# Transformer layer: rotary attention, then top-4 mixture-of-experts feed-forward, with layer norms

A Trainium2 kernel in raw Bass, and a series of changes to it. Each change is traced through the code, then its result is given.

The kernel normalizes 512 tokens of four batches, runs 64 attention head slots (32 pairs of heads), then routes the tokens and runs 144 feed-forward items, 36 blocks for each of four batches. `run_slots` unrolls the first and last turns of eight slots and loops over the middle, and each engine runs its own `slot` program with look-ahead offsets given by `live`. Operands are split into a high and a low float32r part so that several matmuls add up to near-fp32 products in PSUM. Sync issues the DMAs that swap rotary halves and stack Q and K into the two-buffer `stacks`, scalar makes copies, high parts and exponentials, vector makes maxima and low parts, and gpsimd rotates Q and K and stages weights. Only semaphore counts order the engines, and most thresholds are computed from the slot, pair or item number.

## The inputs

The reference program's inputs, by name, type and shape:

~~~text
L0_attn_x: float32 [4, 512, 128]
L0_attn_ln_gamma: float32 [128]
L0_attn_ln_beta: float32 [128]
L0_attn_w_qkv: float32 [128, 3072]
L0_attn_w_out: float32 [1024, 128]
L0_attn_b_out: float32 [128]
L0_ffn_router_w: float32 [32, 128]
L0_ffn_router_bias: float32 [32]
L0_ffn_gate_w: float32 [32, 128, 128]
L0_ffn_up_w: float32 [32, 128, 128]
L0_ffn_down_w: float32 [32, 128, 128]
L0_ffn_sgate_w: float32 [512, 128]
L0_ffn_sup_w: float32 [512, 128]
L0_ffn_sdown_w: float32 [128, 512]
~~~

## The kernel

This version passes the check below.

~~~python
from contextlib import ExitStack
import numpy as np
import concourse.bass as bass
from concourse import mybir
F32 = mybir.dt.float32
F32R = mybir.dt.float32r
ALU = mybir.AluOpType
ACT = mybir.ActivationFunctionType
AX_X = mybir.AxisListType.X
P = 128
BATCH, SEQ, D = 4, 512, 128
HEADS, HEAD_DIM = 16, 64
TILES = SEQ // P
PAIRS = HEADS // 2
HEAD_SLOTS = BATCH * HEADS
EXPERTS, HIDDEN, TOP_K = 32, 128, 4
SHARED = 4
BLOCKS = EXPERTS + SHARED
ITEMS = BLOCKS * BATCH
EPS = 1e-5
HALF = HEAD_DIM // 2
def positive(eng, sem, value):
    if not isinstance(value, int) or value > 0:
        eng.wait_ge(sem, value)
def at_most(value, limit):
    return min(value, limit) if isinstance(value, int) else value
def run_slots(eng, slot, total, early, late):
    turns = total // 8
    for n in range(-early, 8):
        slot(n // 8, n % 8, lambda k, n=n: 0 <= n + k < total)
    with eng.Fori(1, turns - 1) as h:
        for r in range(8):
            slot(h, r, lambda k: True)
    for n in range(total - 8, total + late):
        slot(n // 8, n % 8, lambda k, n=n: 0 <= n + k < total)
def layer_program(nc, x, gamma, beta, wqkv, wout, bout, rope, router_w, router_b, ffn_w, out):
    with ExitStack() as ctx:
        def sb(name, shape, dt=F32):
            return ctx.enter_context(nc.sbuf_tensor(name, shape, dt))
        def sem(name):
            return ctx.enter_context(nc.semaphore(name))
        psum = ctx.enter_context(nc.psum_tensor("psum", [P, 8, 512], F32))
        ident = sb("ident", [P, P])
        gamma_c = sb("gamma_c", [P, 1])
        beta_c = sb("beta_c", [P, 1])
        eps_c = sb("eps_c", [P, 1])
        ones_c = sb("ones_c", [P, 1])
        bout_row = sb("bout_row", [P, D])
        rbias_row = sb("rbias_row", [P, EXPERTS])
        router_sb = sb("router_sb", [D, EXPERTS])
        rope_sb = sb("rope_sb", [P, 2, 2, SEQ])
        x_tok = sb("x_tok", [P, BATCH * TILES, D])
        normed_tok = sb("normed_tok", [P, BATCH * TILES, D])
        stats = sb("stats", [P, BATCH * TILES, 6])
        mean_var = sb("mean_var", [P, BATCH * TILES, 2])
        std = sb("std", [P, BATCH * TILES, 1])
        xT = sb("xT", [P, BATCH, SEQ])
        xT_hi = sb("xT_hi", [P, BATCH, SEQ], F32R)
        xT_lo = sb("xT_lo", [P, BATCH, SEQ], F32R)
        wqkv_raw = sb("wqkv_raw", [P, 3, P])
        wqkv_hi = sb("wqkv_hi", [P, 3, P], F32R)
        wqkv_lo = sb("wqkv_lo", [P, 3, P], F32R)
        wout_sb = sb("wout_sb", [P, PAIRS, 2, D])
        qk_flat = sb("qk_flat", [P, 2, SEQ])
        qk_swap = sb("qk_swap", [P, 2, SEQ])
        qk_hi = sb("qk_hi", [P, 2, SEQ], F32R)
        qk_lo = sb("qk_lo", [P, 2, SEQ], F32R)
        stacks = sb("stacks", [P, 2, 2, 3, SEQ], F32R)
        v_flat = sb("v_flat", [P, SEQ])
        v_parts = sb("v_parts", [P, 4, 2, TILES, P], F32R)
        neg_max = sb("neg_max", [P, 4, TILES])
        row_sum = sb("row_sum", [P, 4, TILES])
        inv_sum = sb("inv_sum", [P, 4, TILES])
        probs = sb("probs", [P, 4, TILES, SEQ])
        probsT_hi = sb("probsT_hi", [P, TILES, SEQ], F32R)
        probsT_lo = sb("probsT_lo", [P, TILES, SEQ], F32R)
        headT = sb("headT", [P, 2, SEQ])
        logits = sb("logits", [P, 16, EXPERTS])
        row_stat = sb("row_stat", [P, 4, 16])
        SENT = EXPERTS + 4
        scores_r = sb("scores_r", [P, 16, SENT])
        marked = sb("marked", [P, 16, SENT])
        top8 = sb("top8", [P, 16, 8])
        weights_tok = probs[:, 0, :, :].rearrange("p t (a e) -> p (t a) e", e=P)
        weightsT = sb("weightsT", [P, BATCH, SEQ], F32R)
        ffn_raw = sb("ffn_raw", [P, 2, 3, P])
        ffn_hi = sb("ffn_hi", [P, 2, 3, P], F32R)
        ffn_lo = sb("ffn_lo", [P, 2, 3, P], F32R)
        pick = sb("pick", [P, BLOCKS])
        pick_wide = sb("pick_wide", [P, 2, P], F32R)
        yT = probs[:, 3, :, :]
        silu = probs[:, 1, 0:2, :]
        hidden = probs[:, 1, 2:4, :]
        hidden_w = probs[:, 2, 0:2, :]
        hidden_hi = probsT_hi[:, 0:2, :]
        hidden_lo = probsT_lo[:, 0:2, :]
        x_in = [sem(f"x_in{b}") for b in range(BATCH)]
        consts_in = sem("consts_in")
        ident_step = sem("ident_step")
        eps_set = sem("eps_set")
        back_turned = sem("back_turned")
        summed = sem("summed")
        stats_done = sem("stats_done")
        var_done = sem("var_done")
        std_done = sem("std_done")
        rstd_done = sem("rstd_done")
        normed = sem("normed")
        norm_turned = sem("norm_turned")
        xT_done = sem("xT_done")
        xT_hi_done = sem("xT_hi_done")
        xT_lo_done = sem("xT_lo_done")
        resid_done = sem("resid_done")
        out_done = sem("out_done")
        wqkv_in = sem("wqkv_in")
        wout_in = sem("wout_in")
        wq_staged = [sem(f"wqkv_staged{m}") for m in range(3)]
        wq_step = sem("wq_step")
        q_projected, k_projected, v_projected = sem("q_projected"), sem("k_projected"), sem("v_projected")
        q_flat_done, k_flat_done, v_flat_done = sem("q_flat_done"), sem("k_flat_done"), sem("v_flat_done")
        swapped = [sem("q_swapped"), sem("k_swapped")]
        rope_step = sem("rope_step")
        turned_by = [sem("q_turned_by"), sem("k_turned_by")]
        qk_hi_done = [sem("q_hi_done"), sem("k_hi_done")]
        rotated = [sem("q_rotated"), sem("k_rotated")]
        stacked = [sem("q_stacked"), sem("k_stacked")]
        v_turned = sem("v_turned")
        v_hi_done, v_lo_done = sem("v_hi_done"), sem("v_lo_done")
        scored = sem("scored")
        maxed = sem("maxed")
        exped = sem("exped")
        inverted = sem("inverted")
        probs_turned = sem("probs_turned")
        probsT_hi_done, probsT_lo_done = sem("probsT_hi_done"), sem("probsT_lo_done")
        mixed = sem("mixed")
        headT_done = sem("headT_done")
        head_projected = sem("head_projected")
        y_added = sem("y_added")
        r_logits = sem("r_logits")
        r_step = sem("r_step")
        r_exp = sem("r_exp")
        r_sent = sem("r_sent")
        weights_done = sem("weights_done")
        weights_turned = sem("weights_turned")
        weightsT_copied = sem("weightsT_copied")
        weightsT_done = sem("weightsT_done")
        pick_step = sem("pick_step")
        ffn_in = [sem("ffn_in0"), sem("ffn_in1")]
        ffn_step = sem("ffn_step")
        ffn_staged = sem("ffn_staged")
        gated, upped, spread = sem("gated"), sem("upped"), sem("spread")
        silu_done = sem("silu_done")
        hidden_done = sem("hidden_done")
        hidden_w_done = sem("hidden_w_done")
        hidden_hi_done, hidden_lo_done = sem("hidden_hi_done"), sem("hidden_lo_done")
        downed = sem("downed")
        ffn_y_out = sem("ffn_y_out")
        x_dram = x.rearrange("b (t p) d -> p b t d", p=P)
        out_dram = out.rearrange("b (t p) d -> p b t d", p=P)
        CONSTS = 16 * 7
        block = ctx.enter_context(nc.Block())
        def tiles_of(b):
            return slice(TILES * b, TILES * (b + 1))
        @block.sync
        def _(sp):
            for b in range(BATCH):
                sp.dma_start(x_tok[:, tiles_of(b), :], x_dram[:, b, :, :]).then_inc(x_in[b], 16)
                if b == 0:
                    sp.dma_start(wqkv_raw[:], wqkv[:, 0, :, :]).then_inc(wqkv_in, 16)
                    sp.dma_start(wout_sb[:], wout).then_inc(wout_in, 16)
            sp.dma_start(gamma_c[:], gamma).then_inc(consts_in, 16)
            sp.dma_start(beta_c[:], beta).then_inc(consts_in, 16)
            sp.dma_start(rope_sb[:], rope).then_inc(consts_in, 16)
            sp.dma_start(bout_row[:], bout).then_inc(consts_in, 16)
            sp.dma_start(rbias_row[:], router_b).then_inc(consts_in, 16)
            sp.dma_start(router_sb[:], router_w).then_inc(consts_in, 16)
            sp.dma_start(ffn_raw[:], ffn_w[:, 0:2, :, :]).then_inc(consts_in, 16)
            def value(v):
                if not isinstance(v, int):
                    sp.compute_val(v)
                return v
            def wait_all(*waits):
                for s, v in [(s, value(v)) for s, v in waits]:
                    positive(sp, s, v)
            def swap(m, done, w):
                wait_all((done, w + 1), (rotated[m], w))
                for piece in range(4):
                    src = HALF * piece
                    dst = HALF * (piece ^ 1)
                    sp.dma_start(qk_swap[dst:dst + HALF, m, :], qk_flat[src:src + HALF, m, :])\
                        .then_inc(swapped[m], 16)
            def stack(m, w, buf):
                wait_all((rotated[m], w + 1), (scored, 8 * w - 8))
                for s in range(2):
                    rows = slice(HEAD_DIM * s, HEAD_DIM * (s + 1))
                    top, low = slice(0, HEAD_DIM), slice(HEAD_DIM, P)
                    moves = [(stacks[top, buf, s, m, :], qk_hi), (stacks[low, buf, s, m, :], qk_lo)]
                    if m == 1:
                        moves += [(stacks[top, buf, s, 2, :], qk_lo), (stacks[low, buf, s, 2, :], qk_hi)]
                    for dst, src in moves:
                        sp.dma_start(dst.bitcast(F32), src[rows, m, :].bitcast(F32)).then_inc(stacked[m], 16)
            def slot(h, r, live):
                if r % 2 == 1 and live(5):
                    swap(0, q_flat_done, 4 * h + (r + 5) // 2)
                if r % 2 == 0 and live(4):
                    swap(1, k_flat_done, 4 * h + (r + 4) // 2)
                if r % 2 == 0 and live(2):
                    w, buf = 4 * h + (r + 2) // 2, (r + 2) // 2 % 2
                    stack(0, w, buf)
                    stack(1, w, buf)
                if r == 0 and live(8):
                    nxt = value(h + 1)
                    for m in range(3):
                        sp.wait_ge(wq_staged[m], nxt)
                    sp.dma_start(wqkv_raw[:], wqkv[:, bass.ds(nxt, 1), :, :].rearrange("p a m n -> p (a m) n"))\
                        .then_inc(wqkv_in, 16)
            run_slots(sp, slot, HEAD_SLOTS, 5, 4)
            for par in range(2):
                sp.wait_ge(ffn_staged, par + 1)
                sp.dma_start(ffn_raw[:, par, :, :], ffn_w[:, 2 + par, :, :]).then_inc(ffn_in[par], 16)
            with sp.Fori(1, BLOCKS // 2 - 1) as h:
                for par in range(2):
                    block_no, count = value(2 * h + (2 + par)), value(2 * h + (par + 1))
                    sp.wait_ge(ffn_staged, count)
                    sp.dma_start(ffn_raw[:, par, :, :],
                                 ffn_w[:, bass.ds(block_no, 1), :, :].rearrange("p a m n -> p (a m) n"))\
                        .then_inc(ffn_in[par], 16)
            for b in range(BATCH):
                sp.wait_ge(normed, 2 * BATCH + b + 1)
                sp.dma_start(out_dram[:, b, :, :], normed_tok[:, tiles_of(b), :]).then_inc(out_done, 16)
            sp.wait_ge(out_done, 16 * BATCH)
        @block.tensor
        def _(pe):
            def three(dst, w_hi, w_lo, m_hi, m_lo, start=True, stop=True):
                nc.tensor.matmul(dst, w_lo, m_hi, start=start, stop=False)
                nc.tensor.matmul(dst, w_hi, m_lo, start=False, stop=False)
                return nc.tensor.matmul(dst, w_hi, m_hi, start=False, stop=stop)
            def turn_normed(norm):
                for b in range(BATCH):
                    pe.wait_ge(normed, BATCH * norm + b + 1)
                    for i in range(TILES):
                        mm = nc.tensor.transpose(psum[:, b, i * P:(i + 1) * P], normed_tok[:, TILES * b + i, :], ident[:])
                    mm.then_inc(norm_turned, 1)
            def turn_back(b):
                for i in range(TILES):
                    mm = nc.tensor.transpose(psum[:, 4 + b, i * P:(i + 1) * P], yT[:, b, i * P:(i + 1) * P], ident[:])
                mm.then_inc(back_turned, 1)
            pe.wait_ge(ident_step, 2)
            turn_normed(0)
            pe.wait_ge(xT_lo_done, BATCH)
            def slot(h, r, live):
                t = 8 * h + r
                for q in range(TILES):
                    c = 4 * t + q
                    if live(-2):
                        if q == 0:
                            pe.wait_ge(exped, 4 * (t - 1))
                        positive(pe, probsT_lo_done, c - 8 - 1)
                        for i in range(TILES):
                            mm = nc.tensor.transpose(psum[:, 2 + q % 2, i * P:(i + 1) * P],
                                                     probs[:, (r - 2) % 4, i, q * P:(q + 1) * P], ident[:])
                        mm.then_inc(probs_turned, 1)
                    if live(0):
                        if q == 0 and r % 2 == 0:
                            w = 4 * h + r // 2
                            pe.wait_ge(stacked[0], 64 * w + 64)
                            pe.wait_ge(stacked[1], 128 * w + 128)
                        positive(pe, exped, c - 1)
                        st = stacks[:, r // 2 % 2, r % 2]
                        lhs = st[:, 0, q * P:(q + 1) * P]
                        nc.tensor.matmul(psum[:, q % 2, :], lhs, st[:, 2, :], start=True, stop=False)
                        nc.tensor.matmul(psum[:, q % 2, :], lhs, st[:, 1, :], start=False, stop=True)\
                            .then_inc(scored, 1)
                    back = 2 if q >= 2 else 3
                    if live(-back):
                        j, rr = (q + 2) % 4, (r - back) % 8
                        pe.wait_ge(probsT_lo_done, c - 10 + 1)
                        if j == 0:
                            positive(pe, headT_done, t - back - 1)
                            pair = 4 * h + (r - back) // 2
                            pe.wait_ge(v_lo_done, pair + 1)
                        lhs = v_parts[:, rr // 2, rr % 2, j, :]
                        dst = psum[:, 4 + rr % 2, :]
                        nc.tensor.matmul(dst, lhs, probsT_lo[:, j, :], start=(j == 0), stop=False)
                        nc.tensor.matmul(dst, lhs, probsT_hi[:, j, :], start=False, stop=(j == 3))\
                            .then_inc(mixed, 1)
                    if r % 2 == 1 and live(5):
                        b = (r + 5) // 2 % 4
                        w = 4 * h + (r + 5) // 2
                        if q == 1:
                            positive(pe, v_lo_done, w - 1)
                            positive(pe, k_flat_done, w)
                            pe.wait_ge(wq_staged[0], h + 1 + (r + 5) // 8)
                            three(psum[:, 6, :], wqkv_hi[:, 0, :], wqkv_lo[:, 0, :], xT_hi[:, b, :],
                                  xT_lo[:, b, :]).then_inc(q_projected, 1)
                        if q == 3:
                            pe.wait_ge(q_flat_done, w + 1)
                            pe.wait_ge(wq_staged[1], h + 1 + (r + 5) // 8)
                            three(psum[:, 6, :], wqkv_hi[:, 1, :], wqkv_lo[:, 1, :], xT_hi[:, b, :],
                                  xT_lo[:, b, :]).then_inc(k_projected, 1)
                    if r % 2 == 0 and live(2):
                        b = (r + 2) // 2 % 4
                        w = 4 * h + (r + 2) // 2
                        if q == 1:
                            pe.wait_ge(k_flat_done, at_most(w + 2, PAIRS * BATCH))
                            pe.wait_ge(wq_staged[2], h + 1 + (r + 2) // 8)
                            three(psum[:, 6, :], wqkv_hi[:, 2, :], wqkv_lo[:, 2, :], xT_hi[:, b, :],
                                  xT_lo[:, b, :]).then_inc(v_projected, 1)
                        if q == 3:
                            pe.wait_ge(v_flat_done, w + 1)
                            for i in range(TILES):
                                mm = nc.tensor.transpose(psum[:, 6, i * P:(i + 1) * P],
                                                         v_flat[:, i * P:(i + 1) * P], ident[:])
                            mm.then_inc(v_turned, 1)
                    if q == 3 and live(-3):
                        s = (r - 3) % 2
                        if isinstance(t, int) and t == 3:
                            pe.wait_ge(wout_in, 16)
                        pe.wait_ge(headT_done, t - 3 + 1)
                        positive(pe, y_added, t - 3)
                        weights = wout_sb[:, bass.ds(h + (r - 3) // 8, 1), s, :].rearrange("p a d -> p (a d)")
                        for i in range(TILES):
                            mm = nc.tensor.matmul(psum[:, 7, i * P:(i + 1) * P], headT[:, s, i * P:(i + 1) * P],
                                                  weights, start=True, stop=True)
                        mm.then_inc(head_projected, 1)
            run_slots(pe, slot, HEAD_SLOTS, 5, 4)
            turn_normed(1)
            pe.wait_ge(y_added, HEAD_SLOTS)
            pe.wait_ge(xT_done, 2 * BATCH)
            for n in range(BATCH * TILES):
                mm = nc.tensor.matmul(psum[:, 7, n * EXPERTS:(n + 1) * EXPERTS],
                                      xT[:, n // TILES, (n % TILES) * P:(n % TILES + 1) * P], router_sb[:],
                                      start=True, stop=True)
            mm.then_inc(r_logits, 1)
            pe.wait_ge(weights_done, 1)
            pe.wait_ge(r_sent, 2)
            pe.wait_ge(xT_lo_done, 2 * BATCH)
            for b in range(BATCH):
                for i in range(TILES):
                    mm = nc.tensor.transpose(psum[:, b, i * P:(i + 1) * P], weights_tok[:, TILES * b + i, :],
                                             ident[:])
                mm.then_inc(weights_turned, 1)
            def ffn_slot(h, r, live):
                k, par, b = 8 * h + r, r // 4, r % 4
                if live(0):
                    if b == 0:
                        pe.wait_ge(ffn_staged, 2 * h + par + 1)
                    positive(pe, silu_done, k)
                    three(psum[:, 4, :], ffn_hi[:, par, 0, :], ffn_lo[:, par, 0, :], xT_hi[:, b, :],
                          xT_lo[:, b, :]).then_inc(gated, 1)
                    positive(pe, hidden_done, k)
                    three(psum[:, 5, :], ffn_hi[:, par, 1, :], ffn_lo[:, par, 1, :], xT_hi[:, b, :],
                          xT_lo[:, b, :]).then_inc(upped, 1)
                    if isinstance(k, int) and k < BATCH:
                        pe.wait_ge(weightsT_done, BATCH)
                    positive(pe, hidden_w_done, k)
                    nc.tensor.matmul(psum[:, 6, :], pick_wide[:, par, :], weightsT[:, b, :],
                                     start=True, stop=True).then_inc(spread, 1)
                if live(-2):
                    r2 = (r - 2) % 8
                    par2, b2 = r2 // 4, r2 % 4
                    first = isinstance(k, int) and k - 2 < BATCH
                    last = isinstance(k, int) and k - 2 >= ITEMS - BATCH
                    pe.wait_ge(hidden_lo_done, k - 2 + 1)
                    three(psum[:, b2, :], ffn_hi[:, par2, 2, :], ffn_lo[:, par2, 2, :], hidden_hi[:, r2 % 2, :],
                          hidden_lo[:, r2 % 2, :], start=first, stop=last).then_inc(downed, 1)
            run_slots(pe, ffn_slot, ITEMS, 0, 2)
            pe.wait_ge(hidden_w_done, ITEMS)
            for b in range(BATCH):
                pe.wait_ge(ffn_y_out, b + 1)
                turn_back(b)
        @block.scalar
        def _(act):
            def norm_std(norm):
                for b in range(BATCH):
                    act.wait_ge(var_done, BATCH * norm + b + 1)
                    if norm == 0 and b == 0:
                        act.wait_ge(eps_set, 1)
                    nc.scalar.activation(std[:, tiles_of(b), :], mean_var[:, tiles_of(b), 1:2], ACT.Sqrt,
                                         bias=eps_c[:, 0:1]).then_inc(std_done, 1)
            def high_parts(norm):
                for b in range(BATCH):
                    act.wait_ge(xT_done, BATCH * norm + b + 1)
                    nc.scalar.activation(xT_hi[:, b, :], xT[:, b, :], ACT.Copy).then_inc(xT_hi_done, 1)
            norm_std(0)
            high_parts(0)
            def slot(h, r, live):
                t = 8 * h + r
                for q in range(TILES):
                    c = 4 * t + q
                    if live(-2):
                        act.wait_ge(probs_turned, c - 8 + 1)
                        positive(act, mixed, c - 8 - 3)
                        nc.scalar.activation(probsT_hi[:, q, :], psum[:, 2 + q % 2, :], ACT.Copy)\
                            .then_inc(probsT_hi_done, 1)
                    if live(0):
                        act.wait_ge(maxed, c + 1)
                        if q == 0:
                            positive(act, probs_turned, 4 * t - 12)
                        nc.scalar.activation(probs[:, r % 4, q, :], psum[:, q % 2, :], ACT.Exp,
                                             bias=neg_max[:, r % 4, q:q + 1],
                                             accum_out=row_sum[:, r % 4, q:q + 1]).then_inc(exped, 1)
                    if q == 1 and live(-3):
                        act.wait_ge(mixed, 4 * t - 8)
                        positive(act, head_projected, t - 3 - 1)
                        nc.scalar.activation(headT[:, (r - 3) % 2, :], psum[:, 4 + (r - 3) % 2, :], ACT.Copy)\
                            .then_inc(headT_done, 1)
                    if r % 2 == 1 and q == 2 and live(5):
                        w = 4 * h + (r + 5) // 2
                        act.wait_ge(q_projected, w + 1)
                        positive(act, rotated[0], w)
                        nc.scalar.activation(qk_flat[:, 0, :], psum[:, 6, :], ACT.Copy).then_inc(q_flat_done, 1)
                    if r % 2 == 0 and q == 0 and live(4):
                        w = 4 * h + (r + 4) // 2
                        act.wait_ge(k_projected, w + 1)
                        positive(act, rotated[1], w)
                        nc.scalar.activation(qk_flat[:, 1, :], psum[:, 6, :], ACT.Copy).then_inc(k_flat_done, 1)
                    if r % 2 == 0 and q == 2 and live(2):
                        w = 4 * h + (r + 2) // 2
                        act.wait_ge(v_projected, w + 1)
                        positive(act, v_turned, w)
                        nc.scalar.activation(v_flat[:], psum[:, 6, :], ACT.Copy).then_inc(v_flat_done, 1)
                    for m, when in ((0, r % 2 == 0 and q == 3 and live(4)), (1, r % 2 == 1 and q == 1 and live(3))):
                        if when:
                            w = 4 * h + (r + 4 - m) // 2
                            act.wait_ge(turned_by[m], w + 1)
                            positive(act, stacked[m], (64 + 64 * m) * w)
                            nc.scalar.activation(qk_hi[:, m, :], qk_flat[:, m, :], ACT.Copy)\
                                .then_inc(qk_hi_done[m], 1)
                    if r % 2 == 1 and q == 0 and live(1):
                        w, buf = 4 * h + (r + 1) // 2, (r + 1) // 2 % 4
                        act.wait_ge(v_turned, w + 1)
                        positive(act, mixed, 8 * w - 24)
                        nc.scalar.activation(
                            v_parts[:, buf, :, :, 0:HEAD_DIM].rearrange("p s i d -> p i s d"),
                            psum[:, 6, :].rearrange("p (i s d) -> p i s d", i=TILES, s=2),
                            ACT.Copy).then_inc(v_hi_done, 1)
            run_slots(act, slot, HEAD_SLOTS, 5, 4)
            norm_std(1)
            for b in range(BATCH):
                act.wait_ge(norm_turned, BATCH + b + 1)
                nc.scalar.activation(xT[:, b, :], psum[:, b, :], ACT.Copy).then_inc(xT_done, 1)
            high_parts(1)
            act.wait_ge(r_step, 3)
            nc.scalar.activation(scores_r[:, :, 0:EXPERTS], logits[:], ACT.Exp).then_inc(r_exp, 1)
            for b in range(BATCH):
                act.wait_ge(weights_turned, b + 1)
                nc.scalar.activation(weightsT[:, b, :], psum[:, b, :], ACT.Copy).then_inc(weightsT_copied, 1)
            def ffn_slot(h, r, live):
                k = 8 * h + r
                if live(0):
                    act.wait_ge(gated, k + 1)
                    positive(act, hidden_done, k - 1)
                    nc.scalar.activation(silu[:, r % 2, :], psum[:, 4, :], ACT.Silu).then_inc(silu_done, 1)
                if live(-1):
                    act.wait_ge(hidden_w_done, k)
                    positive(act, downed, k - 2)
                    nc.scalar.activation(hidden_hi[:, (r - 1) % 2, :], hidden_w[:, (r - 1) % 2, :], ACT.Copy)\
                        .then_inc(hidden_hi_done, 1)
            run_slots(act, ffn_slot, ITEMS, 0, 1)
            for b in range(BATCH):
                act.wait_ge(downed, ITEMS - BATCH + b + 1)
                nc.scalar.activation(yT[:, b, :], psum[:, b, :], ACT.Copy).then_inc(ffn_y_out, 1)
            norm_std(2)
        @block.vector
        def _(dve):
            def norm_stats(norm, b):
                for n in range(TILES * b, TILES * (b + 1)):
                    ins = nc.vector.bn_stats(stats[:, n, :], x_tok[:, n, :])
                ins.then_inc(stats_done, 1)
                dve.wait_ge(stats_done, BATCH * norm + b + 1)
                for n in range(TILES * b, TILES * (b + 1)):
                    ins = nc.vector.bn_aggr(mean_var[:, n, :], stats[:, n, :])
                ins.then_inc(var_done, 1)
            def norm_apply(norm, b):
                dve.wait_ge(std_done, BATCH * norm + b + 1)
                nc.vector.reciprocal(std[:, tiles_of(b), :], std[:, tiles_of(b), :]).then_inc(rstd_done, 1)
                dve.wait_ge(rstd_done, BATCH * norm + b + 1)
                for n in range(TILES * b, TILES * (b + 1)):
                    ins = nc.vector.tensor_scalar(normed_tok[:, n, :], x_tok[:, n, :],
                                                  mean_var[:, n, 0:1], std[:, n, :], ALU.subtract, ALU.mult)
                ins.then_inc(normed, 1)
            def add_back(b):
                dve.wait_ge(back_turned, b + 1)
                nc.vector.tensor_tensor(x_tok[:, tiles_of(b), :],
                                        psum[:, 4 + b, :].rearrange("p (i d) -> p i d", i=TILES),
                                        normed_tok[:, tiles_of(b), :], ALU.add).then_inc(summed, 1)
                dve.wait_ge(summed, b + 1)
            nc.vector.memset(eps_c[:], EPS).then_inc(eps_set, 1)
            for b in range(BATCH):
                dve.wait_ge(x_in[b], 16)
                norm_stats(0, b)
            for b in range(BATCH):
                norm_apply(0, b)
            dve.wait_ge(consts_in, CONSTS)
            for b in range(BATCH):
                dve.wait_ge(norm_turned, b + 1)
                nc.vector.tensor_scalar(xT[:, b, :], psum[:, b, :], gamma_c[:, 0:1], beta_c[:, 0:1],
                                        ALU.mult, ALU.add).then_inc(xT_done, 1)
            for b in range(BATCH):
                dve.wait_ge(xT_hi_done, b + 1)
                nc.vector.tensor_tensor(xT_lo[:, b, :], xT[:, b, :], xT_hi[:, b, :].bitcast(F32),
                                        ALU.subtract).then_inc(xT_lo_done, 1)
            def slot(h, r, live):
                t = 8 * h + r
                for q in range(TILES):
                    c = 4 * t + q
                    if live(0):
                        dve.wait_ge(scored, c + 1)
                        if q == 0:
                            positive(dve, exped, 4 * t - 12)
                        nc.vector.tensor_reduce(neg_max[:, r % 4, q:q + 1], psum[:, q % 2, :], AX_X, ALU.max,
                                                negate=True).then_inc(maxed, 1)
                    if live(-2):
                        dve.wait_ge(probsT_hi_done, c - 8 + 1)
                        nc.vector.tensor_tensor(probsT_lo[:, q, :], psum[:, 2 + q % 2, :],
                                                probsT_hi[:, q, :].bitcast(F32), ALU.subtract)\
                            .then_inc(probsT_lo_done, 1)
                    if q == 0 and live(-1):
                        dve.wait_ge(exped, 4 * t)
                        positive(dve, y_added, t - 4)
                        nc.vector.reciprocal(inv_sum[:, (r - 1) % 4, :], row_sum[:, (r - 1) % 4, :])\
                            .then_inc(inverted, 1)
                    if q == 0 and r % 2 == 1 and live(1):
                        w, buf = 4 * h + (r + 1) // 2, (r + 1) // 2 % 4
                        dve.wait_ge(v_hi_done, w + 1)
                        for s in range(2):
                            ins = nc.vector.tensor_tensor(
                                v_parts[:, buf, s, :, HEAD_DIM:P],
                                psum[:, 6, :].rearrange("p (i s d) -> p i s d", i=TILES, s=2)[:, :, s, :],
                                v_parts[:, buf, s, :, 0:HEAD_DIM].bitcast(F32), ALU.subtract)
                        ins.then_inc(v_lo_done, 1)
                    if q == 1 and live(-4):
                        b = (r - 4) // 2 % 4
                        dve.wait_ge(head_projected, t - 3)
                        positive(dve, y_added, t - 4)
                        if isinstance(t, int) and t == 4:
                            dve.wait_ge(resid_done, 1)
                        for i in range(TILES):
                            n = TILES * b + i
                            ins = nc.vector.scalar_tensor_tensor(
                                x_tok[:, n, :], psum[:, 7, i * P:(i + 1) * P], inv_sum[:, (r - 4) % 4, i:i + 1],
                                x_tok[:, n, :], ALU.mult, ALU.add)
                        ins.then_inc(y_added, 1)
            run_slots(dve, slot, HEAD_SLOTS, 5, 4)
            dve.wait_ge(y_added, HEAD_SLOTS)
            for b in range(BATCH):
                norm_stats(1, b)
            for b in range(BATCH):
                norm_apply(1, b)
            for b in range(BATCH):
                dve.wait_ge(xT_hi_done, BATCH + b + 1)
                nc.vector.tensor_tensor(xT_lo[:, b, :], xT[:, b, :], xT_hi[:, b, :].bitcast(F32),
                                        ALU.subtract).then_inc(xT_lo_done, 1)
            step = [0]
            def chain(ins):
                step[0] += 1
                ins.then_inc(r_step, 1)
                dve.wait_ge(r_step, step[0])
            def wide(v):
                return v.rearrange("p (n a) -> p n a", a=1).broadcast_to([P, 16, EXPERTS])
            best, total = row_stat[:, 0, :], row_stat[:, 1, :]
            dve.wait_ge(r_logits, 1)
            chain(nc.vector.tensor_tensor(logits[:], psum[:, 7, :].rearrange("p (n e) -> p n e", e=EXPERTS),
                                          rbias_row[:].rearrange("p (a e) -> p a e", a=1)
                                          .broadcast_to([P, 16, EXPERTS]), ALU.add))
            chain(nc.vector.tensor_reduce(best, logits[:], AX_X, ALU.max))
            chain(nc.vector.tensor_tensor(logits[:], logits[:], wide(best), ALU.subtract))
            dve.wait_ge(r_exp, 1)
            dve.wait_ge(r_sent, 1)
            soft = scores_r[:, :, 0:EXPERTS]
            chain(nc.vector.tensor_reduce(total, soft, AX_X, ALU.add))
            chain(nc.vector.reciprocal(total, total))
            chain(nc.vector.tensor_tensor(soft, soft, wide(total), ALU.mult))
            for n in range(16):
                ins = nc.vector.max(top8[:, n, :], scores_r[:, n, 0:EXPERTS])
            chain(ins)
            chain(nc.vector.memset(top8[:, :, TOP_K:8], -1.0))
            for n in range(16):
                ins = nc.vector.match_replace(marked[:, n, :], top8[:, n, :], scores_r[:, n, :], -2.0)
            chain(ins)
            chosen = weights_tok[:, :, 0:EXPERTS]
            chain(nc.vector.scalar_tensor_tensor(chosen, marked[:, :, 0:EXPERTS], -2.0, soft,
                                                 ALU.is_equal, ALU.mult))
            chain(nc.vector.tensor_reduce(total, chosen, AX_X, ALU.add))
            chain(nc.vector.tensor_scalar(total, total, 1e-12, None, ALU.max))
            chain(nc.vector.reciprocal(total, total))
            chain(nc.vector.tensor_tensor(chosen, chosen, wide(total), ALU.mult))
            nc.vector.tensor_copy(weights_tok[:, :, EXPERTS:2 * EXPERTS], chosen).then_inc(weights_done, 1)
            lo_rows = slice(EXPERTS, 2 * EXPERTS)
            for b in range(BATCH):
                dve.wait_ge(weightsT_copied, b + 1)
                nc.vector.tensor_tensor(weightsT[lo_rows, b, :], psum[lo_rows, b, :],
                                        weightsT[lo_rows, b, :].bitcast(F32), ALU.subtract)\
                    .then_inc(weightsT_done, 1)
            def ffn_slot(h, r, live):
                k = 8 * h + r
                if live(0):
                    dve.wait_ge(silu_done, k + 1)
                    dve.wait_ge(upped, k + 1)
                    nc.vector.tensor_tensor(hidden[:, r % 2, :], psum[:, 5, :], silu[:, r % 2, :], ALU.mult)\
                        .then_inc(hidden_done, 1)
                    dve.wait_ge(spread, k + 1)
                    dve.wait_ge(hidden_done, k + 1)
                    positive(dve, hidden_lo_done, k - 1)
                    nc.vector.tensor_tensor(hidden_w[:, r % 2, :], psum[:, 6, :], hidden[:, r % 2, :], ALU.mult)\
                        .then_inc(hidden_w_done, 1)
            run_slots(dve, ffn_slot, ITEMS, 0, 0)
            for b in range(BATCH):
                add_back(b)
                norm_stats(2, b)
            for b in range(BATCH):
                norm_apply(2, b)
        @block.gpsimd
        def _(pool):
            nc.gpsimd.memset(ident[:], 0.0).then_inc(ident_step, 1)
            pool.wait_ge(ident_step, 1)
            nc.gpsimd.affine_select(out=ident[:], in_=ident[:], compare_op=ALU.not_equal, fill=1.0, base=0,
                                    pattern=[[-1, P]], channel_multiplier=1).then_inc(ident_step, 1)
            picks = [0]
            def pick_chain(ins):
                picks[0] += 1
                ins.then_inc(pick_step, 1)
                pool.wait_ge(pick_step, picks[0])
            pick_chain(nc.gpsimd.memset(pick[:], 0.0))
            for first in (0, EXPERTS):
                pick_chain(nc.gpsimd.affine_select(out=pick[:, 0:EXPERTS], in_=pick[:, 0:EXPERTS],
                                                   compare_op=ALU.not_equal, fill=1.0, base=-first,
                                                   pattern=[[-1, EXPERTS]], channel_multiplier=1))
            pick_chain(nc.gpsimd.affine_select(out=pick[:, EXPERTS:BLOCKS], in_=pick[:, EXPERTS:BLOCKS],
                                               compare_op=ALU.not_equal, fill=1.0, base=-2 * EXPERTS,
                                               pattern=[[0, SHARED]], channel_multiplier=1))
            nc.gpsimd.memset(scores_r[:, :, EXPERTS:SENT], -1.0).then_inc(r_sent, 1)
            pick_chain(nc.gpsimd.memset(ones_c[:], 1.0))
            rope_n, wq_n, ffn_n = [0], [0], [0]
            def split(hi, lo, raw, step, base, beside=None):
                one = ones_c[:, 0:1]
                if len(raw.shape) == 3:
                    one = one.rearrange("p (a b) -> p a b", a=1)
                nc.gpsimd.tensor_tensor(hi, raw, one.broadcast_to(list(raw.shape)), ALU.mult).then_inc(step, 1)
                if beside:
                    beside()
                pool.wait_ge(step, base + 1)
                return nc.gpsimd.tensor_tensor(lo, raw, hi.bitcast(F32), ALU.subtract)
            def stage_qkv(m, n):
                pool.wait_ge(wqkv_in, 16 * n + 16)
                used = (q_projected, k_projected, v_projected)[m]
                positive(pool, used, 4 * n)
                split(wqkv_hi[:, m, :], wqkv_lo[:, m, :], wqkv_raw[:, m, :], wq_step, 3 * n + m)\
                    .then_inc(wq_staged[m], 1)
            def rotate(m, w):
                done = (q_flat_done, k_flat_done)[m]
                pool.wait_ge(done, w + 1)
                pool.wait_ge(swapped[m], 64 * w + 64)
                nc.gpsimd.tensor_tensor(qk_flat[:, m, :], qk_flat[:, m, :], rope_sb[:, m, 0, :], ALU.mult)
                nc.gpsimd.tensor_tensor(qk_swap[:, m, :], qk_swap[:, m, :], rope_sb[:, m, 1, :], ALU.mult)\
                    .then_inc(rope_step, 1)
                pool.wait_ge(rope_step, 2 * w + m + 1)
                nc.gpsimd.tensor_tensor(qk_flat[:, m, :], qk_flat[:, m, :], qk_swap[:, m, :], ALU.add)\
                    .then_inc(turned_by[m], 1)
            def low_parts(m, w):
                pool.wait_ge(qk_hi_done[m], w + 1)
                nc.gpsimd.tensor_tensor(qk_lo[:, m, :], qk_flat[:, m, :], qk_hi[:, m, :].bitcast(F32),
                                        ALU.subtract).then_inc(rotated[m], 1)
            for m in range(3):
                stage_qkv(m, 0)
            pool.wait_ge(consts_in, CONSTS)
            pool.wait_ge(normed, BATCH)
            nc.gpsimd.tensor_tensor(x_tok[:], x_tok[:], bout_row[:].rearrange("p (a d) -> p a d", a=1)
                                    .broadcast_to([P, BATCH * TILES, D]), ALU.add).then_inc(resid_done, 1)
            def slot(h, r, live):
                t = 8 * h + r
                if r % 2 == 0 and live(4):
                    w = 4 * h + (r + 4) // 2
                    rotate(0, w)
                    rotate(1, w)
                    low_parts(0, w)
                    low_parts(1, w)
                if r == 2 and live(6):
                    stage_qkv(0, h + 1)
                    stage_qkv(1, h + 1)
                if r == 5 and live(0) and live(3):
                    stage_qkv(2, h + 1)
            run_slots(pool, slot, HEAD_SLOTS, 5, 4)
            pool.wait_ge(probs_turned, 4 * HEAD_SLOTS)
            nc.gpsimd.memset(weights_tok[:, :, 2 * EXPERTS:P], 0.0).then_inc(pick_step, 1)
            pool.wait_ge(pick_step, picks[0] + 1)
            nc.gpsimd.memset(weights_tok[:, :, 2 * EXPERTS:2 * EXPERTS + 1], 1.0).then_inc(r_sent, 1)
            def stage_block(h, par):
                e = 2 * h + par
                if isinstance(h, int) and h == 0:
                    pool.wait_ge(consts_in, CONSTS)
                else:
                    pool.wait_ge(ffn_in[par], 16 * h)
                positive(pool, downed, 4 * e - 4)
                def widen():
                    nc.gpsimd.tensor_copy(pick_wide[:, par, :], pick[:, bass.ds(e, 1)].broadcast_to([P, P]))
                split(ffn_hi[:, par, :, :], ffn_lo[:, par, :, :], ffn_raw[:, par, :, :], ffn_step, e, widen)\
                    .then_inc(ffn_staged, 1)
            stage_block(0, 0)
            stage_block(0, 1)
            def ffn_slot(h, r, live):
                k, par = 8 * h + r, r // 4
                if live(0):
                    pool.wait_ge(hidden_hi_done, k + 1)
                    nc.gpsimd.tensor_tensor(hidden_lo[:, r % 2, :], hidden_w[:, r % 2, :],
                                            hidden_hi[:, r % 2, :].bitcast(F32), ALU.subtract)\
                        .then_inc(hidden_lo_done, 1)
                if r % 4 == 0 and live(4) and (not isinstance(h, int) or h > 0 or par == 1):
                    if par == 0:
                        stage_block(h, 1)
                    else:
                        stage_block(h + 1, 0)
            run_slots(pool, ffn_slot, ITEMS, 0, 0)
def rope_tables():
    inv_freq = (np.float32(1.0) / np.float32(10000.0) ** (np.arange(0, HEAD_DIM, 2, dtype=np.float32) / np.float32(HEAD_DIM)))
    ang = np.arange(SEQ, dtype=np.float32)[None, :] * inv_freq.astype(np.float32)[:, None]
    cos, sin = np.cos(ang), np.sin(ang)
    cos = np.concatenate([cos] * 4, 0)
    sin = np.concatenate([-sin, sin] * 2, 0)
    k = np.stack([cos, sin], 1)
    return np.ascontiguousarray(np.stack([k * np.float32(HEAD_DIM ** -0.5), k], 1).astype(np.float32))
def kernel(**inputs):
    import numpy as _np
    import concourse.bacc as _bacc
    from concourse import mybir as _mybir
    from concourse.bass_utils import run_bass_kernel_spmd as _run
    a = {k: _np.asarray(v) for k, v in inputs.items()}
    wqkv = a["L0_attn_w_qkv"].reshape(D, 3, PAIRS, P).transpose(0, 2, 1, 3)
    wo = a["L0_attn_w_out"].reshape(PAIRS, 2, HEAD_DIM, D).transpose(2, 0, 1, 3)
    wo = _np.concatenate([wo, wo], 0)
    gate = _np.concatenate([a["L0_ffn_gate_w"], a["L0_ffn_sgate_w"].reshape(SHARED, HIDDEN, D)], 0).transpose(2, 0, 1)
    up = _np.concatenate([a["L0_ffn_up_w"], a["L0_ffn_sup_w"].reshape(SHARED, HIDDEN, D)], 0).transpose(2, 0, 1)
    down = _np.concatenate([a["L0_ffn_down_w"].transpose(2, 0, 1),
                            a["L0_ffn_sdown_w"].reshape(D, SHARED, HIDDEN).transpose(2, 1, 0)], 1)
    ffn = _np.stack([gate, up, down], 2)
    arrays = {
        "x": a["L0_attn_x"],
        "gamma": a["L0_attn_ln_gamma"].reshape(D, 1),
        "beta": a["L0_attn_ln_beta"].reshape(D, 1),
        "wqkv": wqkv,
        "wout": wo,
        "bout": _np.broadcast_to(a["L0_attn_b_out"], (P, D)),
        "rope": rope_tables(),
        "router_w": a["L0_ffn_router_w"].T,
        "router_b": _np.broadcast_to(a["L0_ffn_router_bias"], (P, EXPERTS)),
        "ffn_w": ffn,
    }
    arrays = {f"in_{k}": _np.ascontiguousarray(v) for k, v in arrays.items()}
    nc = _bacc.Bacc("TRN2", target_bir_lowering=False, num_devices=1)
    args = [nc.dram_tensor(k, v.shape, _mybir.dt.from_np(v.dtype), kind="ExternalInput").ap()
            for k, v in arrays.items()]
    out = nc.dram_tensor("out_0", (BATCH, SEQ, D), _mybir.dt.float32, kind="ExternalOutput").ap()
    layer_program(nc, *args, out)
    r = _run(nc, [arrays], core_ids=[0])
    return r.results[0]["out_0"]
~~~

## The check

Each version is built for the chip and then run in the instruction-level simulator with its race detector on. The run must end, and the outputs must be finite and agree with the reference within bounds. A version can fail by a data race (a PSUM bank conflict among them), a semaphore race, a deadlock, NaN or inf, wrong values, a read of memory that it has not written, or a refusal by the build. The simulator fills memory that was never written with NaN and refuses most reads of bytes that still belong to an earlier tile.

## Change 1, to the kernel above

~~~diff
--- before.py
+++ after.py
@@ -599,12 +599,18 @@
                     dve.wait_ge(upped, k + 1)
                     nc.vector.tensor_tensor(hidden[:, r % 2, :], psum[:, 5, :], silu[:, r % 2, :], ALU.mult)\
                         .then_inc(hidden_done, 1)
+                if live(-1):
+                    dve.wait_ge(hidden_hi_done, k)
+                    nc.vector.tensor_tensor(hidden_lo[:, (r - 1) % 2, :], hidden_w[:, (r - 1) % 2, :],
+                                            hidden_hi[:, (r - 1) % 2, :].bitcast(F32), ALU.subtract)\
+                        .then_inc(hidden_lo_done, 1)
+                if live(0):
                     dve.wait_ge(spread, k + 1)
                     dve.wait_ge(hidden_done, k + 1)
                     positive(dve, hidden_lo_done, k - 1)
                     nc.vector.tensor_tensor(hidden_w[:, r % 2, :], psum[:, 6, :], hidden[:, r % 2, :], ALU.mult)\
                         .then_inc(hidden_w_done, 1)
-            run_slots(dve, ffn_slot, ITEMS, 0, 0)
+            run_slots(dve, ffn_slot, ITEMS, 0, 1)
             for b in range(BATCH):
                 add_back(b)
                 norm_stats(2, b)
~~~

The vector engine's `ffn_slot` gains a subtract that writes `hidden_lo` and increments `hidden_lo_done`, its `run_slots` gets one late slot, and the gpsimd `ffn_slot` is left as it was. Two things are to be checked: whether each `hidden_lo` slot is written in order with its other accesses, and whether every wait on `hidden_lo_done` still counts one increment per item.

In slot k the vector engine now writes `hidden_lo[:, (r - 1) % 2, :]` for item k - 1 after `dve.wait_ge(hidden_hi_done, k)`. The gpsimd `ffn_slot` still writes `hidden_lo[:, r % 2, :]` for item k after `pool.wait_ge(hidden_hi_done, k + 1)`. For item 0 both waits are for a count of 1, and both outputs are slot 0, a view of `probsT_lo`.

That count comes from the scalar copy, which stands behind `hidden_w` of item 0 and behind no later vector work. Gpsimd never waits on `hidden_lo_done`, and the vector engine's `positive(dve, hidden_lo_done, k - 1)` first waits at k = 2. Nothing orders the two writes of item 0, so they race.

`hidden_lo_done` now rises twice per item, 288 times for 144 items, while `pe.wait_ge(hidden_lo_done, k - 2 + 1)` counts one per item. The down matmul of item 0 may therefore pass after either writer. This second fault comes later: one `hidden_hi_done` increment releases both writers, whereas a matmul needs a finished write first.

Verdict: it fails with a data race.

Result: the version failed with a data race.

~~~text
RaceCondition: Single-core race (core 0)
WRITE(probsT_lo) without proper synchronization with prior op WRITE(probsT_lo) which is DVE instruction #1066, but this WRITE is only synchronized with DVE instructions through #1064.
Prior Instruction I-5148 : DVE TensorTensor wait:S[hidden_hi_done]>=1 out=[dt.float32r@probsT_lo_set:[[2048, 128], [1, 512]]] in=[dt.float32@probs_set+4096:[[8192, 128], [1, 512]], dt.float32@probsT_hi_set:[[2048, 128], [1, 512]]] op=AluOpType.subtract  update:S[hidden_lo_done]++1
Current Instruction I-5806 :  PL TensorTensor wait:S[hidden_hi_done]>=1 out=[dt.float32r@probsT_lo_set:[[2048, 128], [1, 512]]] in=[dt.float32@probs_set+4096:[[8192, 128], [1, 512]], dt.float32@probsT_hi_set:[[2048, 128], [1, 512]]] op=AluOpType.subtract  update:S[hidden_lo_done]++1
~~~

## Change 2, to the kernel above

~~~diff
--- before.py
+++ after.py
@@ -63,8 +63,8 @@
         wout_sb = sb("wout_sb", [P, PAIRS, 2, D])
         qk_flat = sb("qk_flat", [P, 2, SEQ])
         qk_swap = sb("qk_swap", [P, 2, SEQ])
-        qk_hi = sb("qk_hi", [P, 2, SEQ], F32R)
-        qk_lo = sb("qk_lo", [P, 2, SEQ], F32R)
+        qk_hi = sb("qk_hi", [P, 2, 2, SEQ], F32R)
+        qk_lo = sb("qk_lo", [P, 2, 2, SEQ], F32R)
         stacks = sb("stacks", [P, 2, 2, 3, SEQ], F32R)
         v_flat = sb("v_flat", [P, SEQ])
         v_parts = sb("v_parts", [P, 4, 2, TILES, P], F32R)
@@ -122,7 +122,7 @@
         turned_by = [sem("q_turned_by"), sem("k_turned_by")]
         qk_hi_done = [sem("q_hi_done"), sem("k_hi_done")]
         rotated = [sem("q_rotated"), sem("k_rotated")]
-        stacked = [sem("q_stacked"), sem("k_stacked")]
+        stacked = sem("stacked")
         v_turned = sem("v_turned")
         v_hi_done, v_lo_done = sem("v_hi_done"), sem("v_lo_done")
         scored = sem("scored")
@@ -188,16 +188,16 @@
                     dst = HALF * (piece ^ 1)
                     sp.dma_start(qk_swap[dst:dst + HALF, m, :], qk_flat[src:src + HALF, m, :])\
                         .then_inc(swapped[m], 16)
-            def stack(m, w, buf):
-                wait_all((rotated[m], w + 1), (scored, 8 * w - 8))
+            def stack(w, buf):
+                wait_all((rotated[0], w + 1), (rotated[1], w + 1), (scored, 8 * w - 8))
+                top, low = slice(0, HEAD_DIM), slice(HEAD_DIM, P)
                 for s in range(2):
                     rows = slice(HEAD_DIM * s, HEAD_DIM * (s + 1))
-                    top, low = slice(0, HEAD_DIM), slice(HEAD_DIM, P)
-                    moves = [(stacks[top, buf, s, m, :], qk_hi), (stacks[low, buf, s, m, :], qk_lo)]
-                    if m == 1:
-                        moves += [(stacks[top, buf, s, 2, :], qk_lo), (stacks[low, buf, s, 2, :], qk_hi)]
-                    for dst, src in moves:
-                        sp.dma_start(dst.bitcast(F32), src[rows, m, :].bitcast(F32)).then_inc(stacked[m], 16)
+                    for dst, src in ((stacks[top, buf, s, 0:2, :], qk_hi[rows, buf, :, :]),
+                                     (stacks[low, buf, s, 0:2, :], qk_lo[rows, buf, :, :]),
+                                     (stacks[top, buf, s, 2, :], qk_lo[rows, buf, 1, :]),
+                                     (stacks[low, buf, s, 2, :], qk_hi[rows, buf, 1, :])):
+                        sp.dma_start(dst.bitcast(F32), src.bitcast(F32)).then_inc(stacked, 16)
             def slot(h, r, live):
                 if r % 2 == 1 and live(5):
                     swap(0, q_flat_done, 4 * h + (r + 5) // 2)
@@ -205,8 +205,7 @@
                     swap(1, k_flat_done, 4 * h + (r + 4) // 2)
                 if r % 2 == 0 and live(2):
                     w, buf = 4 * h + (r + 2) // 2, (r + 2) // 2 % 2
-                    stack(0, w, buf)
-                    stack(1, w, buf)
+                    stack(w, buf)
                 if r == 0 and live(8):
                     nxt = value(h + 1)
                     for m in range(3):
@@ -262,8 +261,7 @@
                     if live(0):
                         if q == 0 and r % 2 == 0:
                             w = 4 * h + r // 2
-                            pe.wait_ge(stacked[0], 64 * w + 64)
-                            pe.wait_ge(stacked[1], 128 * w + 128)
+                            pe.wait_ge(stacked, 128 * w + 128)
                         positive(pe, exped, c - 1)
                         st = stacks[:, r // 2 % 2, r % 2]
                         lhs = st[:, 0, q * P:(q + 1) * P]
@@ -419,12 +417,12 @@
                         act.wait_ge(v_projected, w + 1)
                         positive(act, v_turned, w)
                         nc.scalar.activation(v_flat[:], psum[:, 6, :], ACT.Copy).then_inc(v_flat_done, 1)
-                    for m, when in ((0, r % 2 == 0 and q == 3 and live(4)), (1, r % 2 == 1 and q == 1 and live(3))):
+                    for m, when in ((0, r % 2 == 0 and q == 3 and live(4)), (1, r % 2 == 1 and q == 2 and live(3))):
                         if when:
                             w = 4 * h + (r + 4 - m) // 2
                             act.wait_ge(turned_by[m], w + 1)
-                            positive(act, stacked[m], (64 + 64 * m) * w)
-                            nc.scalar.activation(qk_hi[:, m, :], qk_flat[:, m, :], ACT.Copy)\
+                            positive(act, stacked, 128 * w - 128)
+                            nc.scalar.activation(qk_hi[:, (r + 4 - m) // 2 % 2, m, :], qk_flat[:, m, :], ACT.Copy)\
                                 .then_inc(qk_hi_done[m], 1)
                     if r % 2 == 1 and q == 0 and live(1):
                         w, buf = 4 * h + (r + 1) // 2, (r + 1) // 2 % 4
@@ -657,9 +655,9 @@
                 pool.wait_ge(rope_step, 2 * w + m + 1)
                 nc.gpsimd.tensor_tensor(qk_flat[:, m, :], qk_flat[:, m, :], qk_swap[:, m, :], ALU.add)\
                     .then_inc(turned_by[m], 1)
-            def low_parts(m, w):
+            def low_parts(m, w, buf):
                 pool.wait_ge(qk_hi_done[m], w + 1)
-                nc.gpsimd.tensor_tensor(qk_lo[:, m, :], qk_flat[:, m, :], qk_hi[:, m, :].bitcast(F32),
+                nc.gpsimd.tensor_tensor(qk_lo[:, buf, m, :], qk_flat[:, m, :], qk_hi[:, buf, m, :].bitcast(F32),
                                         ALU.subtract).then_inc(rotated[m], 1)
             for m in range(3):
                 stage_qkv(m, 0)
@@ -669,15 +667,15 @@
                                     .broadcast_to([P, BATCH * TILES, D]), ALU.add).then_inc(resid_done, 1)
             def slot(h, r, live):
                 t = 8 * h + r
-                if r % 2 == 0 and live(4):
-                    w = 4 * h + (r + 4) // 2
-                    rotate(0, w)
-                    rotate(1, w)
-                    low_parts(0, w)
-                    low_parts(1, w)
                 if r == 2 and live(6):
                     stage_qkv(0, h + 1)
                     stage_qkv(1, h + 1)
+                if r % 2 == 0 and live(4):
+                    w, buf = 4 * h + (r + 4) // 2, (r + 4) // 2 % 2
+                    rotate(0, w)
+                    rotate(1, w)
+                    low_parts(0, w, buf)
+                    low_parts(1, w, buf)
                 if r == 5 and live(0) and live(3):
                     stage_qkv(2, h + 1)
             run_slots(pool, slot, HEAD_SLOTS, 5, 4)
~~~

The change double-buffers `qk_hi` and `qk_lo`, merges the stacking copies into eight DMAs per pair on one semaphore `stacked`, and reorders some scalar and gpsimd work. Two things are to be checked: whether each `stacked` threshold can be reached only by the DMAs of the pairs it stands for, and whether the new order of `stage_qkv` and `rotate` leaves no cycle of waits.

`stack` issues eight DMAs of 16 per pair, 128 in all, and the tensor engine's threshold `128 * w + 128` stands for pairs 0 to w. The DMAs of pair w + 1 wait for `rotated` at w + 2 and `scored` at 8w. The latter is the last score of pair w - 1, which the tensor engine makes before it reaches the wait for pair w. `rotated` rests on the `qk_hi` copy of pair w + 1, whose wait on `stacked` is 128w, pairs up to w - 1.

So at w = 30 the DMAs of two pairs share `stacked` in flight. The Trainium skill's DMA page states that completion is not FIFO per issuing engine and that a later DMA's increments can fill an earlier one's count. With w = 30, an increment of pair 31 can replace a missing one of pair 30, and the wait passes before `stacks[:, 0]` is complete.

In slot 8h + 2, `stage_qkv` needs the projections of pair 4h + 3, which `rotate` needs too, and a load from sync slot 8h, behind the rotation of pair 4h + 1. That closes no cycle; the shared count decides.

Verdict: it fails with a semaphore race.

Result: the version failed with a semaphore race.

~~~text
SemaphoreRace: SP (I-382) increments semaphore 141:stacked from 3968 to 3984 and is not ordered after PE (I-1891)'s wait for it >= 3968, which can be met by SP (I-371) (incremented it to 3856), SP (I-372) (incremented it to 3872), SP (I-373) (incremented it to 3888), SP (I-374) (incremented it to 3904), SP (I-375) (incremented it to 3920), SP (I-376) (incremented it to 3936), SP (I-377) (incremented it to 3952), SP (I-378) (incremented it to 3968) and also by SP (I-372) (incremented it to 3872), SP (I-373) (incremented it to 3888), SP (I-374) (incremented it to 3904), SP (I-375) (incremented it to 3920), SP (I-376) (incremented it to 3936), SP (I-377) (incremented it to 3952), SP (I-378) (incremented it to 3968) and this update: on hardware the wait may pass after either.
~~~

## Change 3, to the kernel above

~~~diff
--- before.py
+++ after.py
@@ -122,7 +122,7 @@
         turned_by = [sem("q_turned_by"), sem("k_turned_by")]
         qk_hi_done = [sem("q_hi_done"), sem("k_hi_done")]
         rotated = [sem("q_rotated"), sem("k_rotated")]
-        stacked = [sem("q_stacked"), sem("k_stacked")]
+        stacked = [sem("stacked0"), sem("stacked1")]
         v_turned = sem("v_turned")
         v_hi_done, v_lo_done = sem("v_hi_done"), sem("v_lo_done")
         scored = sem("scored")
@@ -261,9 +261,7 @@
                         mm.then_inc(probs_turned, 1)
                     if live(0):
                         if q == 0 and r % 2 == 0:
-                            w = 4 * h + r // 2
-                            pe.wait_ge(stacked[0], 64 * w + 64)
-                            pe.wait_ge(stacked[1], 128 * w + 128)
+                            pe.wait_ge(stacked[r // 2 % 2], 128 * (2 * h + r // 4 + 1))
                         positive(pe, exped, c - 1)
                         st = stacks[:, r // 2 % 2, r % 2]
                         lhs = st[:, 0, q * P:(q + 1) * P]
~~~

The two `stacked` semaphores are renamed, and the tensor engine's two waits per pair become one wait on `stacked[r // 2 % 2]`, while `stack` and the scalar engine are unchanged. Two things are to be checked: whether the index and threshold of that wait match the increments `stack` makes, and whether the wait covers every DMA into the `stacks` buffer that the matmuls read.

`stack(m, w, buf)` increments `stacked[m]`: four DMAs per pair for m = 0, which is 64, and eight for m = 1, which is 128. The index is Q or K, but the new wait indexes by pair parity. In slot 0 it asks for `stacked[0]` at 128, and pair 0 supplies 64. The other 64 must come from `stack(0, 1, 1)`.

Sync issues that in slot 0, behind `swap(1, k_flat_done, 2)`, which waits for `k_flat_done` at 3. The scalar engine makes that third K copy in slot 0 at q = 0, behind the exponential of c = 0, which waits for `maxed` at 1. The vector engine's maximum waits for `scored` at 1. The tensor engine makes that score after the wait on `stacked[0]`. The circle is closed and every engine in it stops.

As to coverage, the slot 0 wait names only the Q semaphore, while the matmuls also read `st[:, 1, :]` and `st[:, 2, :]`, filled under `stacked[1]`. This second fault is never reached, because the tensor engine does not pass the wait.

Verdict: it deadlocks.

Result: the version deadlocked.

~~~text
DeadlockException: Deadlock detected!
simulate(): machine quiescent with 27 timeline(s) still parked — deadlock:
  core 0 I-108: parked on SemWait { wait: SyncWait { sync_type: semaphore, id: 130, ant_name: Some("k_flat_done"), wait_mode: sem_ge_imm, wait_value: Some(3), wait_reg: None }, receive_overhead_ns: 0 }
  core 0 I-2753: parked on DeviceAcquire { device: Engine { engine: Activation, component: WAIT_STAGE }, role: OTHER, parts: DeviceParts { mask: 65535, mode: 0 } }
  core 0 I-2753: parked on SemWait { wait: SyncWait { sync_type: semaphore, id: 147, ant_name: Some("maxed"), wait_mode: sem_ge_imm, wait_value: Some(1), wait_reg: None }, receive_overhead_ns: 8 }
  core 0 I-2755: parked on DeviceAcquire { device: Engine { engine: Activation, component: WAIT_STAGE }, role: OTHER, parts: DeviceParts { mask: 65535, mode: 0 } }
[cut]
~~~

## Change 4, to the kernel above

~~~diff
--- before.py
+++ after.py
@@ -63,8 +63,8 @@
         wout_sb = sb("wout_sb", [P, PAIRS, 2, D])
         qk_flat = sb("qk_flat", [P, 2, SEQ])
         qk_swap = sb("qk_swap", [P, 2, SEQ])
-        qk_hi = sb("qk_hi", [P, 2, SEQ], F32R)
-        qk_lo = sb("qk_lo", [P, 2, SEQ], F32R)
+        qk_hi = sb("qk_hi", [P, 2, 2, SEQ], F32R)
+        qk_lo = sb("qk_lo", [P, 2, 2, SEQ], F32R)
         stacks = sb("stacks", [P, 2, 2, 3, SEQ], F32R)
         v_flat = sb("v_flat", [P, SEQ])
         v_parts = sb("v_parts", [P, 4, 2, TILES, P], F32R)
@@ -122,7 +122,7 @@
         turned_by = [sem("q_turned_by"), sem("k_turned_by")]
         qk_hi_done = [sem("q_hi_done"), sem("k_hi_done")]
         rotated = [sem("q_rotated"), sem("k_rotated")]
-        stacked = [sem("q_stacked"), sem("k_stacked")]
+        stacked = [sem("stacked0"), sem("stacked1")]
         v_turned = sem("v_turned")
         v_hi_done, v_lo_done = sem("v_hi_done"), sem("v_lo_done")
         scored = sem("scored")
@@ -188,16 +188,16 @@
                     dst = HALF * (piece ^ 1)
                     sp.dma_start(qk_swap[dst:dst + HALF, m, :], qk_flat[src:src + HALF, m, :])\
                         .then_inc(swapped[m], 16)
-            def stack(m, w, buf):
-                wait_all((rotated[m], w + 1), (scored, 8 * w - 8))
+            def stack(w, buf):
+                wait_all((rotated[0], w + 1), (rotated[1], w + 1), (scored, 8 * w - 8))
+                top, low = slice(0, HEAD_DIM), slice(HEAD_DIM, P)
                 for s in range(2):
                     rows = slice(HEAD_DIM * s, HEAD_DIM * (s + 1))
-                    top, low = slice(0, HEAD_DIM), slice(HEAD_DIM, P)
-                    moves = [(stacks[top, buf, s, m, :], qk_hi), (stacks[low, buf, s, m, :], qk_lo)]
-                    if m == 1:
-                        moves += [(stacks[top, buf, s, 2, :], qk_lo), (stacks[low, buf, s, 2, :], qk_hi)]
-                    for dst, src in moves:
-                        sp.dma_start(dst.bitcast(F32), src[rows, m, :].bitcast(F32)).then_inc(stacked[m], 16)
+                    for dst, src in ((stacks[top, buf, s, 0:2, :], qk_hi[rows, buf, :, :]),
+                                     (stacks[low, buf, s, 0:2, :], qk_lo[rows, buf, :, :]),
+                                     (stacks[top, buf, s, 2, :], qk_lo[rows, buf, 1, :]),
+                                     (stacks[low, buf, s, 2, :], qk_hi[rows, buf, 1, :])):
+                        sp.dma_start(dst.bitcast(F32), src.bitcast(F32)).then_inc(stacked[buf], 16)
             def slot(h, r, live):
                 if r % 2 == 1 and live(5):
                     swap(0, q_flat_done, 4 * h + (r + 5) // 2)
@@ -205,8 +205,7 @@
                     swap(1, k_flat_done, 4 * h + (r + 4) // 2)
                 if r % 2 == 0 and live(2):
                     w, buf = 4 * h + (r + 2) // 2, (r + 2) // 2 % 2
-                    stack(0, w, buf)
-                    stack(1, w, buf)
+                    stack(w, buf)
                 if r == 0 and live(8):
                     nxt = value(h + 1)
                     for m in range(3):
@@ -261,9 +260,7 @@
                         mm.then_inc(probs_turned, 1)
                     if live(0):
                         if q == 0 and r % 2 == 0:
-                            w = 4 * h + r // 2
-                            pe.wait_ge(stacked[0], 64 * w + 64)
-                            pe.wait_ge(stacked[1], 128 * w + 128)
+                            pe.wait_ge(stacked[r // 2 % 2], 128 * (2 * h + r // 4 + 1))
                         positive(pe, exped, c - 1)
                         st = stacks[:, r // 2 % 2, r % 2]
                         lhs = st[:, 0, q * P:(q + 1) * P]
@@ -419,12 +416,13 @@
                         act.wait_ge(v_projected, w + 1)
                         positive(act, v_turned, w)
                         nc.scalar.activation(v_flat[:], psum[:, 6, :], ACT.Copy).then_inc(v_flat_done, 1)
-                    for m, when in ((0, r % 2 == 0 and q == 3 and live(4)), (1, r % 2 == 1 and q == 1 and live(3))):
+                    for m, when in ((0, r % 2 == 0 and q == 3 and live(4)), (1, r % 2 == 1 and q == 2 and live(3))):
                         if when:
                             w = 4 * h + (r + 4 - m) // 2
                             act.wait_ge(turned_by[m], w + 1)
-                            positive(act, stacked[m], (64 + 64 * m) * w)
-                            nc.scalar.activation(qk_hi[:, m, :], qk_flat[:, m, :], ACT.Copy)\
+                            buf = (r + 4 - m) // 2 % 2
+                            positive(act, stacked[buf], 128 * (2 * h + (r + 4 - m) // 4))
+                            nc.scalar.activation(qk_hi[:, buf, m, :], qk_flat[:, m, :], ACT.Copy)\
                                 .then_inc(qk_hi_done[m], 1)
                     if r % 2 == 1 and q == 0 and live(1):
                         w, buf = 4 * h + (r + 1) // 2, (r + 1) // 2 % 4
@@ -657,9 +655,9 @@
                 pool.wait_ge(rope_step, 2 * w + m + 1)
                 nc.gpsimd.tensor_tensor(qk_flat[:, m, :], qk_flat[:, m, :], qk_swap[:, m, :], ALU.add)\
                     .then_inc(turned_by[m], 1)
-            def low_parts(m, w):
+            def low_parts(m, w, buf):
                 pool.wait_ge(qk_hi_done[m], w + 1)
-                nc.gpsimd.tensor_tensor(qk_lo[:, m, :], qk_flat[:, m, :], qk_hi[:, m, :].bitcast(F32),
+                nc.gpsimd.tensor_tensor(qk_lo[:, buf, m, :], qk_flat[:, m, :], qk_hi[:, buf, m, :].bitcast(F32),
                                         ALU.subtract).then_inc(rotated[m], 1)
             for m in range(3):
                 stage_qkv(m, 0)
@@ -669,15 +667,15 @@
                                     .broadcast_to([P, BATCH * TILES, D]), ALU.add).then_inc(resid_done, 1)
             def slot(h, r, live):
                 t = 8 * h + r
-                if r % 2 == 0 and live(4):
-                    w = 4 * h + (r + 4) // 2
-                    rotate(0, w)
-                    rotate(1, w)
-                    low_parts(0, w)
-                    low_parts(1, w)
                 if r == 2 and live(6):
                     stage_qkv(0, h + 1)
                     stage_qkv(1, h + 1)
+                if r % 2 == 0 and live(4):
+                    w, buf = 4 * h + (r + 4) // 2, (r + 4) // 2 % 2
+                    rotate(0, w)
+                    rotate(1, w)
+                    low_parts(0, w, buf)
+                    low_parts(1, w, buf)
                 if r == 5 and live(0) and live(3):
                     stage_qkv(2, h + 1)
             run_slots(pool, slot, HEAD_SLOTS, 5, 4)
~~~

The change double-buffers `qk_hi` and `qk_lo`, merges the stacking copies into eight DMAs per pair, gives each buffer its own `stacked` semaphore, and reorders some scalar and gpsimd work. Two things are to be checked: whether each `stacked[buf]` has only one pair's DMAs in flight at a time, and whether the reordered `stage_qkv`, `rotate` and `qk_hi` copies leave no cycle of waits.

`stack(w, buf)` adds 8 × 16 = 128 to `stacked[buf]`, with buf equal to w % 2, so the next user of the same semaphore is pair w + 2. Its DMAs wait for `scored` at 8w + 8, all eight scores of pair w, which follow the tensor engine's wait for 128 × (w // 2 + 1). They also wait for both `rotated` counts at w + 3, behind the `qk_hi` copies whose wait is 128 × (w // 2 + 1). Every wait for pair w has passed before pair w + 2 adds anything. The same scalar wait frees the `qk_hi` and `qk_lo` buffer.

In slot 8h + 2, `stage_qkv` needs the Q and K projections of pair 4h + 3, made in slot 8h + 1, which `rotate` needs too. Its load is issued in sync slot 8h, behind pair 4h + 1, rotated in gpsimd slot 8h - 2.

The K copy of pair w, now at q = 2, stands behind the `q_flat_done` copy of pair w + 1. That one waits for `rotated[0]` at w + 1, and gpsimd runs `low_parts(0, w, buf)` before `low_parts(1, w, buf)`. For w = 4h + 3 it also needs the Q projection of pair 4h + 4, whose weights `stage_qkv(0, h + 1)` now stages before `low_parts(1, w, buf)` waits for the K copy; in the old order that would have been a cycle. Each wait points to earlier work.

Verdict: it passes the check.

Result: the version passed the check.
